# A change to a kernel

A Trainium2 kernel in raw Bass. Each change is traced through the code before it is run; then its result is given, and at the end why.

## The inputs

From the reference program:

~~~python
kernel_name = 'mk_lm_tower_d1_tok_ids256_r4_4aa2df'
~~~

The reference program's inputs, by name, type and shape:

~~~text
x: int32 [128, 128]
L0_tok_spans0: int32 [1024, 4]
L0_tok_spans1: int32 [1024, 4]
L0_tok_spans2: int32 [1024, 4]
L0_tok_emb_table: float32 [8000, 192]
L0_tok_w_down: float32 [192, 64]
L0_tok_b_down: float32 [64]
L0_tok_wc1: float32 [64, 256]
L0_tok_bc1: float32 [256]
L0_tok_wc2: float32 [256, 64]
L0_tok_bc2: float32 [64]
L0_attn_time_w: float32 [512]
L0_attn_time_mix_k: float32 [1, 1, 64]
L0_attn_time_mix_v: float32 [1, 1, 64]
L0_attn_time_mix_r: float32 [1, 1, 64]
L0_attn_Wk: float32 [64, 64]
L0_attn_Wv: float32 [64, 64]
L0_attn_Wr: float32 [64, 64]
L0_attn_Wo: float32 [64, 64]
L0_ffn_Wq_pk: float32 [64, 512]
L0_ffn_pk_keys: float32 [2, 64, 8, 32]
L0_ffn_Wq: float32 [64, 512]
L0_ffn_keys_table: float32 [32768, 64]
L0_ffn_values_table: float32 [32768, 64]
L0_ffn_Wo: float32 [512, 64]
~~~

## The kernel

This version passes the check below. Parts that the changes do not touch are left out, as marked.

~~~python
from contextlib import ExitStack
import concourse.bass as bass
from concourse import mybir
import numpy as np
F32 = mybir.dt.float32
# ... lines 6 to 11 stand in the diff
P = 128
B, T, C = 128, 128, 64
N_TOK = B * T
VOCAB, D_EMB = 8000, 192
N_SPAN, SPAN, ROUNDS = 1024, 4, 3
PAD = -100.0
EPS = 1e-5
HEADS, KEYS, TOPK = 8, 64, 16
NUM_KV = KEYS * KEYS
D_KEY = 32
TIME_LEN = 512
NEG = -3.0e38
MASKED = -1.0e30
BLOCK = 4
BT = BLOCK * T
UNITS = (B // BLOCK) * HEADS
CI, CJ = 16, 8
NI, NJ = KEYS // CI, KEYS // CJ
CHUNKS = NI * NJ
SLOTS = 2 * CHUNKS
SIDE0_ROWS, SIDE1_ROWS = 4 * CI, 4 * CJ
# ... lines 33 to 44 stand in the diff
PAIRS = sum(RUNS)
def wait(eng, sem, value):
    if isinstance(value, int) and value <= 0:
        return
    eng.wait_ge(sem, value)
def tower(nc, x, spans0, spans1, spans2, emb_table, w_down, b_down, wc1, bc1, wc2, bc2,
          time_w, mix_k, mix_v, mix_r, Wk, Wv, Wr, Wo, Wq_pk, pk_keys, Wq, keys_table,
          values_table, Wo_ffn, out):
    ctx = ExitStack()
    with ctx:
        def sb(name, shape, dt):
            return ctx.enter_context(nc.sbuf_tensor(name, shape, dt))
        def pb(name):
# ... lines 58 to 61 left out
            return nc.dram_tensor(name, shape, dt, kind="Internal").ap()
        buf_d = dram("buf_d", (N_TOK, C), F32)
        tgt_d = dram("tgt_d", (ROUNDS, N_SPAN), F32)
        tw_d = dram("tw_d", (2, T), F32)
        tab_d = dram("tab_d", (HEADS, P, CHUNKS, P), F32)
        rows_d = dram("rows_d", (UNITS, 2 * SIDE_ROWS, BT), BF16)
        kv_d = dram("kv_d", (UNITS, P, BT), F32)
        h1_d = dram("h1_d", (B, T, C), F32)
        xn_d = dram("xn_d", (B, C, T), F32)
        combo_s = sb("combo_s", [P, 2 * CHUNKS * BT // 2], F32)
        table_s = sb("table_s", [P, 2 * CHUNKS * P], F32)
        hot_s = sb("hot_s", [P, 2 * HEADS * KEYS * TOPK // 2], F32)
        parts_s = sb("parts_s", [P, HEADS * 2 * SIDE_ROWS // 2], F32)
# ... lines 75 to 81 stand in the diff
        parts1 = parts.rearrange("p (h s r) -> p h s r", h=HEADS, s=2)[:, :, 1, :].rearrange(
            "p h (g q i) -> p h g q i", g=NJ, q=4)
        rowsT = rowsT_s[:, :].bitcast(BF16)
        emb_t = combo_s[:, 0:4 * 4 * D_EMB].rearrange("p (k j d) -> p k j d", k=4, j=4)
        eT1 = combo_s[:, 4096:4096 + 4 * P]
        eT2 = combo_s[:, 5120:5120 + 4 * P]
        src_t = combo_s[:, 8192:8192 + 2048].rearrange("p (g s d) -> p g s d", g=8, s=SPAN)
        mean_t = combo_s[:, 10240:10240 + 512].rearrange("p (g d) -> p g d", g=8)
        meanT = combo_s[:, 10752:10752 + 1024]
        hidT = combo_s[:, 11776:11776 + 2048].rearrange("p (m n) -> p m n", m=2)
        comp_t = combo_s[:, 13824:13824 + 512].rearrange("p (g d) -> p g d", g=8)
        tgt_row = hot_s[:, 0:ROUNDS * N_SPAN].rearrange("p (r n) -> p r n", r=ROUNDS)
        later = hot_s[:, 3072:3072 + 1024]
        same = parts_s[:, 0:1024]
        junk = parts_s[:, 1024:2048]
        id_f = sb("id_f", [P, P], F32)
        id_b = sb("id_b", [P, P], BF16)
        flip = combo_s[:, 14336:14336 + P]
        triT = sb("triT", [P, P], F32)
        toepT = sb("toepT", [P, P], F32)
        toep_raw = combo_s[:, 14464:14464 + P]
        toep_mid = combo_s[:, 14592:14592 + P]
# ... lines 104 to 111 stand in the diff
        wd2 = combo_s[:, 14784:14784 + C]
        wc1_t = combo_s[:, 14848:14848 + 256]
        wc2_t = combo_s[:, 15104:15104 + 128].rearrange("p (m n) -> p m n", m=2)
        ones_r = combo_s[:, 15232:15232 + P]
        bc2_t = combo_s[:, 15360:15360 + C]
        pkq = table_s[:, 0:512]
        keys_t = table_s[:, 512:1024]
        pkqT = table_s[:, 1024:1280].rearrange("p (k c) -> p k c", k=4)
        keysT = table_s[:, 1280:1536].rearrange("p (k c) -> p k c", k=4)
        rowbuf = table_s[:, 0:N_TOK * C // P]
        w_mix = sb("w_mix", [P, 3 * C], F32)
        mixes = sb("mixes", [P, 4], F32)
        wo_a = sb("wo_a", [C, C], F32)
        pk_m = sb("pk_m", [C, 2 * HEADS * KEYS], F32)
# ... lines 126 to 130 left out
        ids_u = combo_s[:, 15808:15808 + P].bitcast(U32)
# ... lines 132 to 134 left out
        sp_u = combo_s[:, 16224:16224 + 96].bitcast(U32).rearrange("p (r m s) -> p r m s", r=ROUNDS, m=8)
# ... lines 136 to 138 left out
        tg_u = sb("tg_u", [P, ROUNDS, 8], U32)
# ... lines 140 to 150 left out
        xxT = sb("xxT", [P, T], F32)
        k_e = sb("k_e", [P, C], F32)
        k_c = sb("k_c", [P, C], F32)
        kv_t = sb("kv_t", [P, C], F32)
        e_r = sb("e_r", [P, C], F32)
        den = sb("den", [P, C], F32)
        rden = sb("rden", [P, C], F32)
        rwkv = sb("rwkv", [P, C], F32)
        rwT = sb("rwT", [C, T], F32)
        h1 = sb("h1", [P, C], F32)
        xn = sb("xn", [P, C], F32)
        xnT = sb("xnT", [C, T], F32)
# ... lines 163 to 170 stand in the diff
        expd = sb("expd", [P, HEADS, PAIRS], F32)
        top_a = sb("top_a", [P, HEADS, 8], F32)
        top_b = sb("top_b", [P, HEADS, 8], F32)
# ... lines 174 to 180 stand in the diff
        h1_c = sb("h1_c", [P, C], F32)
        qT = sb("qT", [C, 4, T], F32)
        att = sb("att", [P, 4, T], F32)
        attT = sb("attT", [P, 4, T], F32)
        vo = sb("vo", [P, 4, C], F32)
        nmax = sb("nmax", [P, 4], F32)
        asum = sb("asum", [P, 4], F32)
        rsum = sb("rsum", [P, 4], F32)
        res = sb("res", [P, C], F32)
        PS = [pb("ps_s0"), pb("ps_s1")]
        PD = [pb("ps_d0"), pb("ps_d1")]
        PO = pb("ps_o")
        XA = pb("ps_a")
        XC = pb("ps_c")
        XO = pb("ps_x")
        XAb = XA[:, :].bitcast(BF16)
        names = """loads_w loads_p loads_q loads_x loads_sp emb_in0 emb_in1 emb_in2 emb_in3 emb_tr
        emb_c1 emb_c2 emb_mm emb_out consts ids_ok sp_ok span_ok tw_w tw_in tgt_w
        tgt_in dup_ok buf_w src_in0 src_in1 masked summed mean_ok mean_tr mean_c hid_mm hid_ok comp_mm
        comp_ok scat_ok prep_step pk_tr pk_c pk_step pk_ok mix_ok toep_tr toep_c toep_mm toep_ok
# ... lines 201 to 209 stand in the diff
        block = ctx.enter_context(nc.Block())
        sp_src = [s.rearrange("(p g) s -> p g s", g=8) for s in (spans0, spans1, spans2)]
        keys_v = keys_table.rearrange("(h g j i2 i) d -> h j i g i2 d", h=HEADS, g=NJ, j=CJ, i2=NI)
        vals_v = values_table.rearrange("(h g j i2 i) d -> h j i g i2 d", h=HEADS, g=NJ, j=CJ, i2=NI)
        @block.sync
        def _(sp):
            sp.dma_start(ids_i, x).then_inc(S["loads_x"], 16)
            for r in range(ROUNDS):
                sp.dma_start(sp_i[:, r], sp_src[r]).then_inc(S["loads_sp"], 16)
            sp.dma_start(wd1, w_down[0:P, :]).then_inc(S["loads_w"], 16)
            sp.dma_start(wd2[0:C], w_down[P:D_EMB, :]).then_inc(S["loads_w"], 16)
            sp.dma_start(wd2[C:C + 1], b_down[None, :]).then_inc(S["loads_w"], 16)
# ... lines 222 to 225 left out
            for lo in (0, C):
                for n, w in enumerate((Wk, Wv, Wr)):
                    sp.dma_start(w_mix[lo:lo + C, n * C:(n + 1) * C], w).then_inc(S["loads_q"], 16)
                for n, m in enumerate((mix_k, mix_v, mix_r)):
                    with nc.allow_non_contiguous_dma(reason="64 channel weights, once"):
# ... lines 231 to 249 left out
            for r in range(ROUNDS):
                sp.dma_start(tgt_row[:, r], tgt_d[r:r + 1, :].to_broadcast([P, N_SPAN])).then_inc(
# ... lines 252 to 267 left out
            def load_unit(u, head, k, done, rows):
                wait(sp, S["pv_done"], done)
                sp.wait_ge(S["rows_w"], rows)
                for g in range(NI):
                    src = rows_d[u, g * SIDE0_ROWS:(g + 1) * SIDE0_ROWS, :]
                    dst = combo[0:SIDE0_ROWS, k].rearrange("p (gj gi) t -> p gj gi t", gi=NI)[:, :, g, :]
                    sp.dma_start(dst, src[:, None, :].to_broadcast([SIDE0_ROWS, NJ, BT])).then_inc(
                        S[f"combo_in{k}"], 16)
                for g in range(NJ):
                    src = rows_d[u, SIDE_ROWS + g * SIDE1_ROWS:SIDE_ROWS + (g + 1) * SIDE1_ROWS, :]
                    sp.dma_start(combo[SIDE0_ROWS:ROWS, k, g * NI:(g + 1) * NI, :],
                                 src[:, None, :].to_broadcast([SIDE1_ROWS, NI, BT])).then_inc(
# ... lines 280 to 285 left out
            def window(t, F, Tl, Bb, Cc, first=False, opening=False, last=False):
# ... lines 287 to 296 left out
                if Cc:
                    wait(sp, S["res_ok"], 2 * c)
                    for k in range(2):
                        sp.wait_ge(S[f"kv_w{k}"], 8 * (2 * t - 8) if Bb else 8 * UNITS)
                    sp.dma_start(kv_c[:, :, :], kv_d[bass.ds((tb - 2) * HEADS, HEADS), :, bass.ds(tq * T, T)].rearrange(
                        "h p t -> p h t")).then_inc(S["c_in"], 16)
                    sp.wait_ge(S["h1_w"], 16 * (c + 1))
                    sp.wait_ge(S["xn_w"], 16 * (c + 1))
                    sp.dma_start(h1_c[:, :], h1_d[bass.ds(c, 1)].rearrange("a t c -> (a t) c")).then_inc(S["c_in"], 16)
                    sp.dma_start(xnT_c[:, :], xn_d[bass.ds(c, 1)].rearrange("a c t -> (a c) t")).then_inc(S["c_in"], 16)
# ... lines 307 to 317 left out
                if Tl:
                    sp.wait_ge(S["rows_c"], 4 * (t + 1))
                    dst = rows_d[bass.ds(tb * HEADS, HEADS), :, bass.ds(tq * T, T)].rearrange(
                        "h (k p) t -> p (h k) t", p=P)
                    sp.dma_start(dst, rowsT.rearrange("p (k t) -> p k t", t=T)).then_inc(S["rows_w"], 16)
# ... lines 323 to 336 left out
            sp.wait_ge(S["rows_w"], 16 * B)
# ... lines 338 to 340 left out
        def _(pool):
            g = nc.gpsimd
            cs = S["consts"]
            g.memset(id_f[:, :], 0.0).then_inc(cs, 1)
            g.memset(id_b[:, :], 0.0).then_inc(cs, 1)
            g.memset(flip, 0.0).then_inc(cs, 1)
            g.memset(triT[:, :], 1.0).then_inc(cs, 1)
            g.memset(causal[:, :], 0.0).then_inc(cs, 1)
            g.memset(sel_s[:, :], 0.0).then_inc(cs, 1)
            g.memset(sel_d[:, :], 0.0).then_inc(cs, 1)
            g.memset(half[:, :], -0.5).then_inc(cs, 1)
            g.memset(junk[:, 0:T], 0.0).then_inc(cs, 1)
            g.memset(ones_r, 1.0).then_inc(cs, 1)
            g.memset(xxT[:, :], 0.0).then_inc(cs, 1)
            for n, m in enumerate((eT2[C:C + 1], meanT[C:C + 1])):
# ... lines 356 to 364 stand in the diff
            pool.wait_ge(cs, 16)
            for m, base, step, op, fill in ((id_f[:, :], 0, -1, ALU.not_equal, 1.0),
                                            (id_b[:, :], 0, -1, ALU.not_equal, 1.0),
                                            (flip, -(P - 1), 1, ALU.not_equal, 1.0)):
                g.affine_select(out=m, in_=m, pattern=[[step, P]], compare_op=op, fill=fill, base=base,
                                channel_multiplier=1).then_inc(cs, 1)
            g.affine_select(out=triT[:, :], in_=triT[:, :], pattern=[[1, P]], compare_op=ALU.is_ge,
                            fill=0.0, base=0, channel_multiplier=-1).then_inc(cs, 1)
            g.affine_select(out=causal[:, :], in_=causal[:, :], pattern=[[-1, P]], compare_op=ALU.is_ge,
                            fill=MASKED, base=0, channel_multiplier=1).then_inc(cs, 1)
            n = 21
            for m, s0, s1 in ((sel_s, (0, CI, 2 * CI), (SIDE0_ROWS, SIDE0_ROWS + CJ, SIDE0_ROWS + 2 * CJ)),
                              (sel_d, (3 * CI,), (SIDE0_ROWS + 3 * CJ,))):
                v = m[:, :].rearrange("r (j i) -> r j i", i=CI)
                for base, pat in [(s, [[0, CJ], [-1, CI]]) for s in s0] + [(s, [[-1, CJ], [0, CI]]) for s in s1]:
                    pool.wait_ge(cs, n)
                    g.affine_select(out=v, in_=v, pattern=pat, compare_op=ALU.not_equal, fill=1.0,
                                    base=-base, channel_multiplier=1).then_inc(cs, 1)
                    n += 1
            pool.wait_ge(S["ids_ok"], 1)
            for n in range(P // 4):
                wait(pool, S["emb_tr"], n - 3)
# ... lines 387 to 417 left out
            def tail(s, t):
                if s == 6:
                    pool.wait_ge(S["shift_ok"], t + 1)
                    wait(pool, S["low_ok"], 2 * t)
                    g.tensor_tensor(resid[:, 0], sim[:, 0], shift0[:, :, None].to_broadcast([P, HEADS, KEYS]),
                                    ALU.subtract).then_inc(S["shifted_ok"], 1)
                    g.tensor_tensor(resid[:, 1], sim[:, 1], top[:, 1, :, 0:1].to_broadcast([P, HEADS, KEYS]),
                                    ALU.subtract).then_inc(S["shifted_ok"], 1)
                if s in (10, 15):
                    if s == 10:
                        pool.wait_ge(S["high_ok"], 2 * (t + 1))
                    else:
                        pool.wait_ge(S["mid_ok"], 2 * (t + 1))
                    for side, pt in enumerate((parts0, parts1)):
                        v = resid[:, side].rearrange("p h (g i) -> p h g i", i=(CI, CJ)[side])
                        if s == 10:
                            g.tensor_tensor(v, v, pt[:, :, :, 0, :], ALU.subtract).then_inc(S["resid_ok"], 1)
# ... lines 435 to 454 stand in the diff
                        tail(s, t)
                    if F:
                        front(s, t + 1)
            run_windows(pool, window)
        @block.tensor
        def _(pe):
            mm, tr = nc.tensor.matmul, nc.tensor.transpose
            def fence(column):
                mm(column, id_b[:, :], id_b[:, 0:1], start=True, stop=True)
            pe.wait_ge(S["consts"], 29)
            pe.wait_ge(S["loads_w"], 48)
            pe.wait_ge(S["loads_q"], 18 * 16)
# ... lines 467 to 471 left out
            for n in range(2 * HEADS):
                wait(pe, S["pk_step"], n)
                k, r = n // 4, (n % 4) * D_KEY
                last = mm(PD[n // HEADS][0:C, (n % HEADS) * KEYS:(n % HEADS + 1) * KEYS],
# ... lines 476 to 500 left out
            for n in range(2 * ROUNDS):
# ... lines 502 to 511 left out
                wait(pe, S["comp_ok"], n)
# ... lines 513 to 519 left out
            def chunk_scores(s, w):
# ... lines 521 to 523 left out
                wait(pe, S["exp_ready"], SLOTS * w + s - 1)
                mm(PS[e][:, :], sel_s[:, :], combo[0:ROWS, k, c, :], start=True, stop=True).then_inc(
                    S["scores_ready"], 1)
            def chunk_test(s, w):
                k, c = s // CHUNKS, s % CHUNKS
                wait(pe, S["weights_ready"], SLOTS * w + s - 1)
                mm(PD[s % 2][:, :], sel_d[:, :], combo[0:ROWS, k, c, :], start=True, stop=True).then_inc(
                    S["test_ready"], 1)
            def chunk_sum(s, w):
                w, s = (w, s) if s >= 0 else (w - 1, s + SLOTS)
                k, c = s // CHUNKS, s % CHUNKS
                if c == 0:
                    wait(pe, S["kv_ready"], 2 * w + k)
                pe.wait_ge(S["weights_ready"], SLOTS * w + s + 1)
                mm(PO[:, :], table[:, k, c, :], W[:, s % 4, :], start=c == 0, stop=c == CHUNKS - 1).then_inc(
                    S["pv_done"], 1)
            def front(s, b):
                if s == 5:
                    pe.wait_ge(S["xn2_ok"], b + 1)
                    wait(pe, S["sim1_ok"], b)
                    wait(pe, S["rows_c"], 4 * b - 4)
# ... lines 545 to 566 left out
                if s == 29:
                    pe.wait_ge(S["xnT_ok"], b + 1)
                    fence(XA[:, 0:1])
                    mm(XA[:, :], xnT[:, :], pk_m[:, 0:512], start=True, stop=True).then_inc(S["sim0_mm"], 1)
                if s == 31:
                    pe.wait_ge(S["sim0_ok"], b + 1)
                    fence(XA[:, 0:1])
                    mm(XA[:, :], xnT[:, :], pk_m[:, 512:1024], start=True, stop=True).then_inc(S["sim1_mm"], 1)
            def tail(s, t, F):
                if s in (34, 36, 38, 40):
                    n = (s - 34) // 2
                    if n == 0:
                        pe.wait_ge(S["tree0_step"], TREE * (t + 1))
                        pe.wait_ge(S["tree1_step"], TREE * (t + 1))
                        pe.wait_ge(S["low_ok"], 2 * (t + 1))
                        if F:
                            pe.wait_ge(S["sim1_ok"], t + 2)
                    else:
                        pe.wait_ge(S["rows_c"], 4 * t + n)
                    fence(XA[:, 0:1])
                    for j in range(8):
                        m = 8 * n + j
# ... lines 589 to 595 stand in the diff
                            pe.wait_ge(S["c_in"], 48 * (c + 1))
                        wait(pe, S["attT_ok"], n)
                        fence(XC[:, 0:1])
                        for h in range(4):
                            last = mm(XC[0:C, h * T:(h + 1) * T], wq_t[:, (4 * hg + h) * C:(4 * hg + h + 1) * C],
                                      xnT_c[:, :], start=True, stop=True)
                        last.then_inc(S["q_mm"], 1)
                    if s == base + 2:
                        pe.wait_ge(S["q_ok"], n + 1)
                        wait(pe, S["vo_ok"], n)
                        wait(pe, S["res_ok"], n)
                        fence(XC[:, 0:1])
                        for h in range(4):
                            last = mm(XC[:, h * T:(h + 1) * T], qT[:, h, :], kv_c[0:C, 4 * hg + h, :],
                                      start=True, stop=True)
                        last.then_inc(S["att_mm"], 1)
                        for h in range(4):
                            last = mm(XO[:, h * C:(h + 1) * C], kv_c[C:P, 4 * hg + h, :], wo_f[C:P, 4 * hg + h, :],
                                      start=True, stop=True)
                        last.then_inc(S["vo_mm"], 1)
                    if s == base + 10:
# ... lines 617 to 621 left out
                    if s == base + 12:
# ... lines 623 to 629 left out
            def window(t, F, Tl, Bb, Cc, first=False, opening=False, last=False):
                w = t - 4
                for s in range(SLOTS):
                    if Bb:
# ... lines 634 to 636 left out
                        elif not last:
# ... lines 638 to 655 left out
        def _(act):
# ... lines 657 to 682 left out
            def chunk_exp(s, w):
                act.wait_ge(S["scores_ready"], SLOTS * w + s + 1)
                wait(act, S["weights_ready"], SLOTS * w + s - 1)
                a(E[:, s % 2, :], PS[s % 2][:, :], ACT.Exp).then_inc(S["exp_ready"], 1)
            def unit_out(k, w):
                act.wait_ge(S["pv_done"], SLOTS * w + CHUNKS * (k + 1))
                wait(act, S[f"kv_w{k}"], 16 * w)
                a(kv_out[:, k, :], PO[:, :], ACT.Copy).then_inc(S["kv_ready"], 1)
            def front(s, b):
                if s == 6:
                    act.wait_ge(S["xn2_tr"], b + 1)
                    a(xxT[0:C, :], XA[0:C, 0:P], ACT.Copy).then_inc(S["xxT_ok"], 1)
                    a(xxT[C:P, 1:T], XA[C:P, 0:T - 1], ACT.Copy).then_inc(S["xxT_ok"], 1)
                if s == 10:
                    act.wait_ge(S["kclip_ok"], b + 1)
                    a(e_r[:, :], XA[:, 128:192], ACT.Exp, scale=-1.0).then_inc(S["er_ok"], 1)
                    a(k_e[:, :], k_c[:, :], ACT.Exp).then_inc(S["k_ok"], 1)
                if s == 19:
                    act.wait_ge(S["rw_tr"], b + 1)
                    a(rwT[:, :], XA[0:C, 320:448], ACT.Copy).then_inc(S["rwT_ok"], 1)
                if s == 28:
# ... lines 704 to 710 stand in the diff
                        a(sim[:, side], XA[:, :].rearrange("p (h k) -> p h k", h=HEADS), ACT.Copy).then_inc(
                            S[f"sim{side}_ok"], 1)
                if s == 53:
                    act.wait_ge(S["gap_ok"], b + 1)
                    a(expd[:, :, :], expd[:, :, :], ACT.Exp).then_inc(S["expd_ok"], 1)
            def tail(s, t):
                if s == 4:
                    act.wait_ge(S["z_ok"], t + 1)
                    a(lnz[:, :], zsum[:, :], ACT.Ln).then_inc(S["lnz_ok"], 1)
                if s in (10, 18):
                    if s == 10:
                        act.wait_ge(S["shifted_ok"], 2 * (t + 1))
                        wait(act, S["rows_tr"], 4 * t)
                    else:
                        act.wait_ge(S["resid_ok"], 2 * (t + 1))
                    part = (s - 10) // 8
                    for side, pt in enumerate((parts0, parts1)):
                        a(pt[:, :, :, part, :], resid[:, side].rearrange("p h (g i) -> p h g i", i=(CI, CJ)[side]),
                          ACT.Copy).then_inc(S[("high_ok", "mid_ok")[part]], 1)
                if s in (35, 37, 39, 41):
                    n = (s - 35) // 2
                    act.wait_ge(S["rows_tr"], 4 * t + n + 1)
                    if n == 0:
# ... lines 734 to 740 stand in the diff
                        a(qT[:, :, :], XC[0:C, :].rearrange("p (h t) -> p h t", h=4), ACT.Copy).then_inc(S["q_ok"], 1)
                    if s == base + 3:
                        act.wait_ge(S["vo_mm"], n + 1)
                        wait(act, S["o_mm"], n)
                        a(vo[:, :, :], XO[:, 0:256].rearrange("p (h d) -> p h d", h=4), ACT.Copy).then_inc(
                            S["vo_ok"], 1)
                    if s == base + 6:
                        act.wait_ge(S["nmax_ok"], n + 1)
                        for h in range(4):
                            a(att[:, h, :], att[:, h, :], ACT.Exp, bias=nmax[:, h:h + 1],
                              accum_out=asum[:, h:h + 1]).then_inc(S["aexp_ok"], 1)
                    if s == base + 9:
# ... lines 753 to 755 left out
                    if s == base + 11:
# ... lines 757 to 778 left out
        def _(dve):
# ... lines 780 to 789 left out
            def from_end(f, n, size):
                step(v.tensor_scalar(n, f, 0.0, float(size), ALU.is_lt, ALU.mult))
                step(v.tensor_tensor(f, f, n, ALU.add))
            dve.wait_ge(S["loads_x"], 16)
            step(v.tensor_copy(ids_f, ids_i))
            step(v.tensor_scalar(ids_n, ids_f, PAD, -PAD, ALU.is_equal, ALU.mult))
            step(v.tensor_tensor(ids_f, ids_f, ids_n, ALU.add))
# ... lines 797 to 801 left out
            step(v.tensor_reduce(tg_f[:, :, :], sp_f[:, :, :, :], AX.X, ALU.max))
            step(v.tensor_scalar(tg_f[:, :, :], tg_f[:, :, :], 1.0, None, ALU.add))
            from_end(tg_f[:, :, :], tg_n[:, :, :], N_TOK)
            step(v.tensor_scalar(tg_n[:, :, :], tg_f[:, :, :], 0.0, 1.0e6, ALU.is_lt, ALU.mult))
            v.tensor_tensor(tg_f[:, :, :], tg_f[:, :, :], tg_n[:, :, :], ALU.add).then_inc(S["sp_ok"], 1)
            step(v.tensor_scalar(sp_m[:, :, :, :], sp_f[:, :, :, :], PAD, None, ALU.not_equal))
            step(v.tensor_reduce(n_in[:, :, :], sp_m[:, :, :, :], AX.X, ALU.add))
            step(v.tensor_scalar(n_in[:, :, :], n_in[:, :, :], 1.0, None, ALU.max))
            step(v.reciprocal(n_in[:, :, :], n_in[:, :, :]))
            step(v.tensor_tensor(sp_f[:, :, :, :], sp_f[:, :, :, :], sp_m[:, :, :, :], ALU.mult))
# ... lines 812 to 820 left out
            step(v.tensor_scalar(mixes[C:P, 0:3], mixes[C:P, 0:3], -1.0, 1.0, ALU.mult, ALU.add))
            for n in range(3):
                v.tensor_scalar(w_mix[:, n * C:(n + 1) * C], w_mix[:, n * C:(n + 1) * C], mixes[:, n:n + 1],
                                None, ALU.mult).then_inc(S["mix_ok"], 1)
            dve.wait_ge(S["tgt_in"], 48)
            for r in range(ROUNDS):
                for m in range(8):
                    step(v.tensor_scalar(same, tgt_row[:, r], tg_f[:, r, m:m + 1], None, ALU.is_equal))
                    step(v.scalar_tensor_tensor(junk, later, float(m), same, op0=ALU.is_gt, op1=ALU.mult,
                                                accum_out=dup[:, r, m:m + 1]))
            step(v.tensor_scalar(dup[:, :, :], dup[:, :, :], 0.0, 1.0e6, ALU.is_gt, ALU.mult))
            step(v.tensor_tensor(tg_f[:, :, :], tg_f[:, :, :], dup[:, :, :], ALU.add))
            v.tensor_copy(tg_u[:, :, :], tg_f[:, :, :]).then_inc(S["dup_ok"], 1)
            for n in range(2 * ROUNDS):
# ... lines 835 to 838 left out
                v.tensor_tensor(src, src, sp_m[:, r, g, :, None].to_broadcast([P, 4, SPAN, C]),
                                ALU.mult).then_inc(S["masked"], 1)
                dve.wait_ge(S["masked"], n + 1)
                v.tensor_tensor(src[:, :, 0:2], src[:, :, 0:2], src[:, :, 2:4], ALU.add).then_inc(S["summed"], 1)
                dve.wait_ge(S["summed"], 2 * n + 1)
                v.tensor_tensor(mean, src[:, :, 0], src[:, :, 1], ALU.add).then_inc(S["summed"], 1)
                dve.wait_ge(S["summed"], 2 * n + 2)
                v.tensor_tensor(mean, mean, n_in[:, r, g, None].to_broadcast([P, 4, C]), ALU.mult).then_inc(
                    S["mean_ok"], 1)
                dve.wait_ge(S["comp_mm"], n + 1)
                wait(dve, S["scat_ok"], 128 * r)
                v.tensor_copy(comp_t[:, g], XO[:, hf * 256:(hf + 1) * 256].rearrange(
                    "p (g d) -> p g d", g=4)).then_inc(S["comp_ok"], 1)
            def chunk_mask(s, w):
                dve.wait_ge(S["exp_ready"], SLOTS * w + s + 1)
# ... lines 854 to 860 stand in the diff
                    v.bn_stats(stats[:, :], h0[:, :]).then_inc(S["stat1_ok"], 1)
                if s == 1:
                    dve.wait_ge(S["stat1_ok"], b + 1)
                    fence()
                    v.bn_aggr(mv[:, :], stats[:, :]).then_inc(S["var1_ok"], 1)
                    dve.wait_ge(S["var1_ok"], b + 1)
                    v.tensor_scalar(vareps[:, :], mv[:, 1:2], EPS, None, ALU.add).then_inc(S["ve1_ok"], 1)
                if s == 3:
                    dve.wait_ge(S["rstd1_ok"], b + 1)
                    wait(dve, S["xn2_tr"], b)
                    v.tensor_scalar(xn2[:, :, :], h0[:, None, :].to_broadcast([P, 2, C]), mv[:, 0:1], rstd[:, :],
                                    ALU.subtract, ALU.mult).then_inc(S["xn2_ok"], 1)
# ... lines 873 to 875 left out
                if s == 11:
                    dve.wait_ge(S["k_ok"], b + 1)
                    v.tensor_tensor(kv_t[:, :], k_e[:, :], XA[:, C:2 * C], ALU.mult).then_inc(S["kv_ok"], 1)
                if s == 14:
                    dve.wait_ge(S["scan_mm"], b + 1)
                    dve.wait_ge(S["er_ok"], b + 1)
                    v.scalar_tensor_tensor(den[:, :], e_r[:, :], 1.0, XA[:, 192:256], op0=ALU.add,
                                           op1=ALU.mult).then_inc(S["den_ok"], 1)
# ... lines 884 to 886 left out
                if s == 16:
                    dve.wait_ge(S["rden_ok"], b + 1)
                    v.tensor_tensor(rwkv[:, :], rden[:, :], XA[:, 256:320], ALU.mult).then_inc(S["rwkv_ok"], 1)
                if s == 21:
                    dve.wait_ge(S["proj_mm"], b + 1)
                    wait(dve, S["h1_w"], 16 * b)
                    v.tensor_tensor(h1[:, :], h0[:, :], XA[:, 448:512], ALU.add).then_inc(S["h1_ok"], 1)
# ... lines 894 to 896 left out
                if s == 23:
# ... lines 898 to 901 left out
                    v.tensor_scalar(vareps[:, :], mv[:, 1:2], EPS, None, ALU.add).then_inc(S["ve2_ok"], 1)
                if s == 25:
                    dve.wait_ge(S["rstd2_ok"], b + 1)
                    v.tensor_scalar(xn[:, :], h1[:, :], mv[:, 0:1], rstd[:, :], ALU.subtract, ALU.mult).then_inc(
                        S["xn_ok"], 1)
                if 31 <= s <= 49:
                    k = s - 31
                    if k == 0:
                        dve.wait_ge(S["sim0_ok"], b + 1)
                        wait(dve, S["shifted_ok"], 2 * b)
                    if k == 2:
                        dve.wait_ge(S["sim1_ok"], b + 1)
                    if k == 1:
                        wait(dve, S["low_ok"], 2 * b)
                    if k > 0:
                        dve.wait_ge(S["topk_step"], 19 * b + k)
                    fence()
                    for g, st in ((k - 3, 3), (k - 2, 2), (k - 1, 1), (k, 0)):
                        if not 0 <= g < 2 * HEADS:
                            continue
                        side, h = g // HEADS, g % HEADS
                        if st == 0:
                            last = v.max(top[:, side, h, 0:8], sim[:, side, h, :])
                        if st == 1:
                            v.max_index(idx[:, side, h, 0:8], top[:, side, h, 0:8], sim[:, side, h, :])
                            last = v.match_replace(simr[:, side, h, :], top[:, side, h, 0:8], sim[:, side, h, :], NEG)
                        if st == 2:
                            last = v.max(top[:, side, h, 8:16], simr[:, side, h, :])
                        if st == 3:
                            last = v.max_index(idx[:, side, h, 8:16], top[:, side, h, 8:16], simr[:, side, h, :])
                    last.then_inc(S["topk_step"], 1)
                if s in (49, 50):
                    v0, v1 = top[:, 0], top[:, 1]
                    if s == 49:
                        dve.wait_ge(S["topk_step"], 19 * (b + 1))
                        for r_ in range(3):
# ... lines 938 to 944 stand in the diff
                                            v0[:, :, r_:r_ + 1].to_broadcast([P, HEADS, RUNS[r_]]),
                                            v1[:, :, 0:RUNS[r_]], ALU.add)
                        v.tensor_tensor(cand[:, :, STARTS[5]:STARTS[8]].rearrange("p h (a b) -> p h a b", b=2),
                                        v0[:, :, 5:8, None].to_broadcast([P, HEADS, 3, 2]),
                                        v1[:, :, None, 0:2].to_broadcast([P, HEADS, 3, 2]), ALU.add)
                        v.tensor_tensor(cand[:, :, STARTS[8]:], v0[:, :, 8:16],
                                        v1[:, :, 0:1].to_broadcast([P, HEADS, 8]), ALU.add).then_inc(S["cand_ok"], 1)
                if 51 <= s <= 61:
                    k = s - 51
                    if k == 0:
                        dve.wait_ge(S["cand_ok"], b + 1)
                        v.tensor_tensor(expd[:, :, :], cand[:, :, :], cand[:, :, 0:1].to_broadcast([P, HEADS, PAIRS]),
                                        ALU.subtract).then_inc(S["gap_ok"], 1)
                    else:
                        dve.wait_ge(S["stair_step"], 11 * b + k)
                        fence()
                    for h, st in ((k - 3, 3), (k - 2, 2), (k - 1, 1), (k, 0)):
                        if not 0 <= h < HEADS:
                            continue
                        if st == 0:
                            last = v.max(top_a[:, h, :], cand[:, h, :])
                        if st == 1:
                            last = v.match_replace(candr[:, h, :], top_a[:, h, :], cand[:, h, :], NEG)
                        if st == 2:
                            last = v.max(top_b[:, h, :], candr[:, h, :])
                        if st == 3:
                            last = v.match_replace(picked[:, h, :], top_b[:, h, :], candr[:, h, :], NEG)
                    last.then_inc(S["stair_step"], 1)
                if s == 62:
                    dve.wait_ge(S["stair_step"], 11 * (b + 1))
                    v.tensor_scalar(picked[:, :, :], picked[:, :, :], NEG / 2, None, ALU.is_lt).then_inc(
                        S["picked_ok"], 1)
                if s == 63:
                    dve.wait_ge(S["picked_ok"], b + 1)
                    dve.wait_ge(S["expd_ok"], b + 1)
                    v.tensor_tensor(expd[:, :, :], expd[:, :, :], picked[:, :, :], ALU.mult).then_inc(
                        S["weighed_ok"], 1)
            def tail(s, t):
# ... lines 983 to 1044 stand in the diff
                        wait(dve, S["att_tr"], n)
                        v.scalar_tensor_tensor(att[:, :, :], XC[:, :].rearrange("p (h t) -> p h t", h=4), C ** -0.5,
                                               causal[:, None, :].to_broadcast([P, 4, T]), op0=ALU.mult,
                                               op1=ALU.add).then_inc(S["masked_ok"], 1)
                    if s == base + 4:
                        dve.wait_ge(S["masked_ok"], n + 1)
                        v.tensor_reduce(nmax[:, :], att[:, :, :], AX.X, ALU.max, negate=True).then_inc(
                            S["nmax_ok"], 1)
                    if s == base + 7:
                        dve.wait_ge(S["aexp_ok"], 4 * (n + 1))
                        v.reciprocal(rsum[:, :], asum[:, :]).then_inc(S["rsum_ok"], 1)
                    if s == base + 13:
                        dve.wait_ge(S["o_mm"], n + 1)
                        if hg == 0:
                            wait(dve, S["out_w"], 16 * c)
                        else:
                            dve.wait_ge(S["res_ok"], n)
                        v.tensor_tensor(res[:, :], (h1_c, res)[hg][:, :], XO[:, 256:256 + C], ALU.add).then_inc(
# ... lines 1063 to 1111 left out
~~~

## The check

Each version is built for the chip and then run in the instruction-level simulator with its race detector on. The run must end, and the outputs must be finite and agree with the reference within bounds. A version can fail by a data race, a semaphore race, a deadlock, NaN or inf, wrong values, a read of memory that it has not written, or a refusal by the build. The simulator fills memory that was never written with NaN and refuses most reads of bytes that still belong to an earlier tile.

## Change 1, to the kernel above

~~~diff
--- before.py
+++ after.py
@@ -6,6 +6,7 @@
 BF16 = mybir.dt.bfloat16
 I32 = mybir.dt.int32
 U32 = mybir.dt.uint32
+U16 = mybir.dt.uint16
 ALU = mybir.AluOpType
 ACT = mybir.ActivationFunctionType
 AX = mybir.AxisListType
@@ -33,12 +34,11 @@
 ROWS = SIDE0_ROWS + SIDE1_ROWS
 SIDE_ROWS = 4 * KEYS
 HOT_SLOTS = (2, 3, 4, 5, 6, 7, 7, 8, 9, 9, 10, 11, 12, 13, 14, 15)
-POOL_WEIGHS = (16, 17, 18, 25)
-DVE_WEIGHS = HEADS - len(POOL_WEIGHS)
+CODE = 32
 TREE = 7
-TREE_SLOTS = {20: ((0, 0),), 21: ((0, 1),), 22: ((0, 2),), 23: ((0, 3),), 24: ((0, 4),), 25: ((0, 5),),
-              26: ((0, 6),), 27: ((1, 0),), 28: ((1, 1),), 29: ((1, 2), (1, 3)), 30: ((1, 4),),
-              31: ((1, 5),), 32: ((1, 6),)}
+TREE_SLOTS = {20: ((1, 0),), 21: ((1, 1),), 22: ((1, 2),), 23: ((1, 3),), 24: ((1, 4),), 25: ((1, 5),),
+              26: ((1, 6),), 27: ((0, 0),), 28: ((0, 1),), 29: ((0, 2), (0, 3)), 30: ((0, 4),),
+              31: ((0, 5),), 32: ((0, 6),)}
 LOAD_UNIT = 16 * (NI + NJ + 1)
 RUNS = [TOPK // (a + 1) for a in range(TOPK)]
 STARTS = [sum(RUNS[:a]) for a in range(TOPK)]
@@ -75,7 +75,7 @@
         rowsT_s = sb("rowsT_s", [P, 32 * P // 2], F32)
         combo = combo_s[:, :].bitcast(BF16).rearrange("p (k c t) -> p k c t", k=2, c=CHUNKS)
         table = table_s[:, :].rearrange("p (k c d) -> p k c d", k=2, c=CHUNKS)
-        hot = hot_s[:, :].bitcast(BF16).rearrange("p (s h i a) -> p s h i a", s=2, h=HEADS, i=KEYS)
+        hot = hot_s[:, :].bitcast(U16).rearrange("p (s h i a) -> p s h i a", s=2, h=HEADS, i=KEYS)
         parts = parts_s[:, :].bitcast(BF16)
         parts0 = parts.rearrange("p (h s r) -> p h s r", h=HEADS, s=2)[:, :, 0, :].rearrange(
             "p h (g q i) -> p h g q i", g=NI, q=4)
@@ -104,8 +104,8 @@
         causal = sb("causal", [P, P], F32)
         sel_s = sb("sel_s", [ROWS, P], BF16)
         sel_d = sb("sel_d", [ROWS, P], BF16)
-        key_no = sb("key_no", [P, KEYS, TOPK], BF16)
-        rank_w = sb("rank_w", [P, TOPK], BF16)
+        key_code = sb("key_code", [P, KEYS, TOPK], U16)
+        rank_no = sb("rank_no", [P, TOPK], U16)
         half = sb("half", [P, 1], F32)
         fence_t = sb("fence_t", [P, 2], F32)
         wd1 = combo_s[:, 14720:14720 + C]
@@ -163,8 +163,8 @@
         sim = sb("sim", [P, 2, HEADS, KEYS], F32)
         simr = sb("simr", [P, 2, HEADS, KEYS], F32)
         top = sb("top", [P, 2, HEADS, TOPK], F32)
-        idx = sb("idx", [P, 2, HEADS, TOPK], U32)
-        idx_b = sb("idx_b", [P, 2, HEADS, TOPK], BF16)
+        idx = sb("idx", [P, 2, HEADS, TOPK], U16)
+        code = sb("code", [P, 2, HEADS, TOPK], U16)
         cand = sb("cand", [P, HEADS, PAIRS], F32)
         candr = sb("candr", [P, HEADS, PAIRS], F32)
         picked = cand
@@ -174,7 +174,7 @@
         zsum = sb("zsum", [P, HEADS], F32)
         lnz = sb("lnz", [P, HEADS], F32)
         shift0 = sb("shift0", [P, HEADS], F32)
-        count = sb("count", [P, HEADS, TOPK], BF16)
+        count = sb("count", [P, HEADS, TOPK], F32)
         resid = simr
         kv_c = sb("kv_c", [P, HEADS, T], F32)
         xnT_c = sb("xnT_c", [C, T], F32)
@@ -201,9 +201,9 @@
         tab_w combo_in0 combo_in1 scores_ready test_ready exp_ready weights_ready pv_done kv_ready kv_w0 kv_w1
         h0_in var1_ok rstd1_ok xn2_ok xn2_tr xxT_ok kvr_mm kclip_ok er_ok k_ok kv_ok scan_mm den_ok
         rden_ok rwkv_ok rw_tr rwT_ok proj_mm h1_ok stat1_ok stat2_ok var2_ok rstd2_ok xn_ok xn_tr xnT_ok h1_w xn_w
-        sim0_mm sim0_ok sim1_mm sim1_ok topk_step idxb_ok cand_ok gap_ok expd_ok stair_step
+        sim0_mm sim0_ok sim1_mm sim1_ok topk_step code_step cand_ok gap_ok expd_ok stair_step
         picked_ok weighed_ok z_ok lnz_ok shift_ok count_ok shifted_ok high_ok resid_ok mid_ok low_ok
-        hot0_ok hot1_ok weigh0_ok weigh1_ok weigh1_pool tree1_step tree0_step rows_tr rows_c rows_w c_in q_mm q_ok
+        hot0_ok hot1_ok tree1_step tree0_step rows_tr rows_c rows_w c_in q_mm q_ok
         att_mm vo_mm vo_ok masked_ok nmax_ok aexp_ok rsum_ok att_ok att_tr attT_ok o_mm res_ok out_w
         fence_v ve1_ok ve2_ok""".split()
         S = {n: sem(n) for n in names}
@@ -356,9 +356,9 @@
                 pool.wait_ge(cs, 11 + n)
                 g.memset(m, 1.0).then_inc(cs, 1)
             pool.wait_ge(cs, 13)
-            g.iota(key_no[:, :, :], [[1, KEYS], [0, TOPK]], base=0, channel_multiplier=0,
+            g.iota(key_code[:, :, :], [[CODE, KEYS], [0, TOPK]], base=0, channel_multiplier=0,
                    allow_small_or_imprecise_dtypes=True).then_inc(cs, 1)
-            g.iota(rank_w[:, :], [[-1, TOPK]], base=TOPK, channel_multiplier=0,
+            g.iota(rank_no[:, :], [[1, TOPK]], base=0, channel_multiplier=0,
                    allow_small_or_imprecise_dtypes=True).then_inc(cs, 1)
             g.iota(later, [[1, N_SPAN]], base=0, channel_multiplier=-8,
                    allow_small_or_imprecise_dtypes=True).then_inc(cs, 1)
@@ -435,20 +435,6 @@
                         else:
                             g.tensor_tensor(pt[:, :, :, 2, :], v, pt[:, :, :, 1, :], ALU.subtract).then_inc(
                                 S["low_ok"], 1)
-                if 5 <= s < 5 + HEADS:
-                    h = s - 5
-                    pool.wait_ge(S["hot0_ok"], HEADS * t + h + 1)
-                    if h == 0:
-                        pool.wait_ge(S["count_ok"], t + 1)
-                    g.tensor_tensor(hot[:, 0, h], hot[:, 0, h],
-                                    count[:, h, None, :].to_broadcast([P, KEYS, TOPK]), ALU.mult).then_inc(
-                        S["weigh0_ok"], 1)
-                if s in POOL_WEIGHS:
-                    h = DVE_WEIGHS + POOL_WEIGHS.index(s)
-                    pool.wait_ge(S["hot1_ok"], HEADS * t + h + 1)
-                    g.tensor_tensor(hot[:, 1, h], hot[:, 1, h],
-                                    rank_w[:, None, :].to_broadcast([P, KEYS, TOPK]), ALU.mult).then_inc(
-                        S["weigh1_pool"], 1)
             def window(t, F, Tl, Bb, Cc, first=False, opening=False, last=False):
                 for s in range(SLOTS):
                     if Tl:
@@ -589,7 +575,7 @@
                         last = tr(XAb[:, j * P:(j + 1) * P], parts[:, m * P:(m + 1) * P], id_b[:, :])
                     last.then_inc(S["rows_tr"], 1)
             def attend(s, c):
-                for hg, base in ((0, 38), (1, 50)):
+                for hg, base in ((1, 38), (1, 50)):
                     n = 2 * c + hg
                     if s == base:
                         if hg == 0:
@@ -704,7 +690,7 @@
                     act.wait_ge(S["xn_tr"], b + 1)
                     wait(act, S["xn_w"], 16 * b)
                     a(xnT[:, :], XA[0:C, 0:P], ACT.Copy).then_inc(S["xnT_ok"], 1)
-                for side, at in ((0, 30), (1, 32)):
+                for side, at in ((1, 30), (1, 32)):
                     if s == at:
                         act.wait_ge(S[f"sim{side}_mm"], b + 1)
                         wait(act, S["shifted_ok"], 2 * b)
@@ -734,7 +720,7 @@
                         wait(act, S["rows_w"], 16 * t)
                     a(rowsT[:, n * 1024:(n + 1) * 1024], XAb[:, :], ACT.Copy).then_inc(S["rows_c"], 1)
             def attend(s, c):
-                for hg, base in ((0, 38), (1, 50)):
+                for hg, base in ((1, 38), (1, 50)):
                     n = 2 * c + hg
                     if s == base + 1:
                         act.wait_ge(S["q_mm"], n + 1)
@@ -854,7 +840,7 @@
                 dve.wait_ge(S["test_ready"], SLOTS * w + s + 1)
                 wait(dve, S["pv_done"], SLOTS * w + s - 3)
                 v.scalar_tensor_tensor(W[:, s % 4, :], PD[s % 2][:, :], float(TOPK), E[:, s % 2, :],
-                                       op0=ALU.is_gt, op1=ALU.mult).then_inc(S["weights_ready"], 1)
+                                       op0=ALU.is_lt, op1=ALU.mult).then_inc(S["weights_ready"], 1)
             def front(s, b):
                 if s == 0:
                     dve.wait_ge(S["h0_in"], 16 * (b + 1))
@@ -938,7 +924,11 @@
                             v.tensor_tensor(cand[:, :, STARTS[r_]:STARTS[r_] + RUNS[r_]],
                                             v0[:, :, r_:r_ + 1].to_broadcast([P, HEADS, RUNS[r_]]),
                                             v1[:, :, 0:RUNS[r_]], ALU.add)
-                        v.tensor_copy(idx_b[:, :, :, :], idx[:, :, :, :]).then_inc(S["idxb_ok"], 1)
+                        v.tensor_scalar(code[:, 0], idx[:, 0], float(CODE), float(TOPK), ALU.mult,
+                                        ALU.add).then_inc(S["code_step"], 1)
+                        v.scalar_tensor_tensor(code[:, 1], idx[:, 1], float(CODE),
+                                               rank_no[:, None, :].to_broadcast([P, HEADS, TOPK]), op0=ALU.mult,
+                                               op1=ALU.add).then_inc(S["code_step"], 1)
                     else:
                         for r_ in (3, 4):
                             v.tensor_tensor(cand[:, :, STARTS[r_]:STARTS[r_] + RUNS[r_]],
@@ -983,62 +973,58 @@
                 if s == 1:
                     dve.wait_ge(S["weighed_ok"], t + 1)
                     v.tensor_reduce(zsum[:, :], expd[:, :, :], AX.X, ALU.add).then_inc(S["z_ok"], 1)
-                with nc.allow_low_precision(reason="counts up to 16 are exact in bf16"):
-                    if s == 2:
-                        for r_ in range(3):
-                            v.tensor_reduce(count[:, :, r_:r_ + 1], picked[:, :, STARTS[r_]:STARTS[r_] + RUNS[r_]],
-                                            AX.X, ALU.add)
-                    if s == 3:
-                        for r_ in (3, 4):
-                            v.tensor_reduce(count[:, :, r_:r_ + 1], picked[:, :, STARTS[r_]:STARTS[r_] + RUNS[r_]],
-                                            AX.X, ALU.add)
-                        v.tensor_reduce(count[:, :, 5:8], picked[:, :, STARTS[5]:STARTS[8]].rearrange(
-                            "p h (a b) -> p h a b", b=2), AX.X, ALU.add)
-                        v.tensor_copy(count[:, :, 8:16], picked[:, :, STARTS[8]:]).then_inc(S["count_ok"], 1)
+                if s == 2:
+                    for r_ in range(3):
+                        v.tensor_reduce(count[:, :, r_:r_ + 1], picked[:, :, STARTS[r_]:STARTS[r_] + RUNS[r_]],
+                                        AX.X, ALU.add)
+                if s == 3:
+                    for r_ in (3, 4):
+                        v.tensor_reduce(count[:, :, r_:r_ + 1], picked[:, :, STARTS[r_]:STARTS[r_] + RUNS[r_]],
+                                        AX.X, ALU.add)
+                    v.tensor_reduce(count[:, :, 5:8], picked[:, :, STARTS[5]:STARTS[8]].rearrange(
+                        "p h (a b) -> p h a b", b=2), AX.X, ALU.add)
+                    v.tensor_copy(count[:, :, 8:16], picked[:, :, STARTS[8]:]).then_inc(S["count_ok"], 1)
+                if s == 4:
+                    dve.wait_ge(S["count_ok"], t + 1)
+                    dve.wait_ge(S["code_step"], 3 * t + 2)
+                    v.scalar_tensor_tensor(code[:, 0], count[:, :, :], -1.0, code[:, 0], op0=ALU.mult,
+                                           op1=ALU.add).then_inc(S["code_step"], 1)
                 if s == 5:
                     dve.wait_ge(S["lnz_ok"], t + 1)
                     v.tensor_tensor(shift0[:, :], top[:, 0, :, 0], lnz[:, :], ALU.add).then_inc(S["shift_ok"], 1)
                 for m in range(2 * HEADS):
                     if s != HOT_SLOTS[m]:
                         continue
-                    side, h = m // HEADS, m % HEADS
+                    side, h = 1 - m // HEADS, m % HEADS
                     if m == 0:
-                        dve.wait_ge(S["idxb_ok"], t + 1)
+                        dve.wait_ge(S["code_step"], 3 * t + 2)
+                        wait(dve, S["tree1_step"], TREE * t)
+                    if m == HEADS:
+                        dve.wait_ge(S["code_step"], 3 * t + 3)
                         wait(dve, S["tree0_step"], TREE * t)
-                    v.tensor_tensor(hot[:, side, h], idx_b[:, side, h, None, :].to_broadcast(
-                        [P, KEYS, TOPK]), key_no[:, :, :], ALU.is_equal).then_inc(S[f"hot{side}_ok"], 1)
-                if 16 <= s < 16 + DVE_WEIGHS:
-                    h = s - 16
-                    dve.wait_ge(S["hot1_ok"], HEADS * t + h + 1)
-                    v.tensor_tensor(hot[:, 1, h], hot[:, 1, h],
-                                    rank_w[:, None, :].to_broadcast([P, KEYS, TOPK]), ALU.mult).then_inc(
-                        S["weigh1_ok"], 1)
+                    v.tensor_tensor(hot[:, side, h], code[:, side, h, None, :].to_broadcast([P, KEYS, TOPK]),
+                                    key_code[:, :, :], ALU.bitwise_xor).then_inc(S[f"hot{side}_ok"], 1)
                 for side, at in TREE_SLOTS.get(s, ()):
                     st = S[f"tree{side}_step"]
                     if at < 4:
-                        if side == 0:
-                            dve.wait_ge(S["weigh0_ok"], HEADS * t + 2 * at + 2)
-                        elif 2 * at < DVE_WEIGHS:
-                            dve.wait_ge(S["weigh1_ok"], DVE_WEIGHS * t + 2 * at + 2)
-                        else:
-                            dve.wait_ge(S["weigh1_pool"], (HEADS - DVE_WEIGHS) * t + 2 * at + 2 - DVE_WEIGHS)
+                        dve.wait_ge(S[f"hot{side}_ok"], HEADS * t + 2 * at + 2)
                         x_ = hot[:, side, 2 * at:2 * at + 2]
-                        v.tensor_tensor(x_[:, :, :, 0:8], x_[:, :, :, 0:8], x_[:, :, :, 8:16], ALU.add).then_inc(st, 1)
+                        v.tensor_tensor(x_[:, :, :, 0:8], x_[:, :, :, 0:8], x_[:, :, :, 8:16], ALU.min).then_inc(st, 1)
                     elif at < 6:
                         n = (4, 2)[at - 4]
                         dve.wait_ge(st, TREE * t + at)
                         x_ = hot[:, side]
                         v.tensor_tensor(x_[:, :, :, 0:n], x_[:, :, :, 0:n], x_[:, :, :, n:2 * n],
-                                        ALU.add).then_inc(st, 1)
+                                        ALU.min).then_inc(st, 1)
                     else:
                         dve.wait_ge(st, TREE * t + at)
                         wait(dve, S["rows_tr"], 4 * t)
                         pt, n = ((parts0, CI), (parts1, CJ))[side]
                         x_ = hot[:, side].rearrange("p h (g i) a -> p h g i a", i=n)
                         v.tensor_tensor(pt[:, :, :, 3, :], x_[:, :, :, :, 0], x_[:, :, :, :, 1],
-                                        ALU.add).then_inc(st, 1)
+                                        ALU.min).then_inc(st, 1)
             def attend(s, c):
-                for hg, base in ((0, 38), (1, 50)):
+                for hg, base in ((1, 38), (1, 50)):
                     n = 2 * c + hg
                     if s == base + 3:
                         dve.wait_ge(S["att_mm"], n + 1)
~~~

### Trace

1. Hunks in order.
- Dtypes: `U16` is added.
- Constants: `POOL_WEIGHS` and `DVE_WEIGHS` go, `CODE = 32` comes. `TREE_SLOTS` now runs side 1 at slots 20-26 and side 0 at 27-32.
- `hot` becomes a U16 view of `hot_s`.
- `key_no`/`rank_w` (BF16) become `key_code`/`rank_no` (U16), the same bytes.
- `idx` goes from U32 to U16; `idx_b` becomes `code` (U16); `count` goes from BF16 to F32.
- Semaphores: `idxb_ok`, `weigh0_ok`, `weigh1_ok`, `weigh1_pool` go; `code_step` comes.
- Pool: two iotas change, and the weighing blocks go from `tail`.
- PE `attend`: `((0, 38), (1, 50))` becomes `((1, 38), (1, 50))`.
- ACT `front`: `((0, 30), (1, 32))` becomes `((1, 30), (1, 32))`.
- ACT `attend`: the same change as in PE.
- DVE `chunk_mask`: `is_gt` becomes `is_lt`.
- DVE `front` at 49: the copy becomes two code instructions.
- DVE `tail`: count in fp32, a code update at s == 4, xor for is_equal, min for add, weighing gone.
- DVE `attend`: the same loop change.

2. Encoding. `code[:, 0]` is 32*idx+16, at most 63*32+16 = 2032; s == 4 subtracts count, leaving 16-count in the low bits. `code[:, 1]` is 32*idx+rank, rank 0 to 15. `key_code` is 32*key. Is the xor then 32*(idx^key)+low? Yes, since low is at most 16. On a match the min gives 16-count or rank; with no match it is at least 32. `sel_d` adds the part-3 rows of both sides, so the sum is below 16 exactly when rank < count. `is_lt` against `float(TOPK)` agrees. A bf16 part may round large values but keeps them at 32 or more, and values to 16 are exact. Arithmetic through the fp32 ALU is exact at this size, and the Trainium skill's raw-bit text makes a uint16 xor exact on the lane. The encoding holds.

3. `code_step` counts. Per block there are two increments at slot 49 and one at tail slot 4, so three. At t = 0 the s == 2 wait is for 2, s == 4 waits for 2 and makes it 3, and m == HEADS (slot 9) waits for 3. At t = 1 the values are 5, 5, 6. All increments come from DVE. The counts agree.

4. Removed waits. `weigh*` waits were in Pool `tail` and the tree; the tree now waits on `hot{side}_ok` at 8t+2at+2. Side 1 hots take slots 2 to 9 and its tree starts at 20; side 0 hots end at slot 15 and its tree starts at 27. At m == 0 the wait is on `tree1_step` 7t, at m == HEADS on `tree0_step` 7t. The printed order holds.

5. Names and first writes. `key_code` and `rank_no` are written by Pool iotas that keep their `cs` increments, so `pool.wait_ge(cs, 16)` and PE's 29 still count the same. `idx` is written by `max_index` before `topk_step` reaches 19(b+1), which slot 49 waits for. `code[:, 1]` reads `idx[:, 1]` and `rank_no`, both written. Nothing printed refers to `idx_b` or `rank_w` any more. Space: `idx` loses 512 bytes, `count` gains 256, so there is no growth. Whether a U16 `max_index` output is accepted, the Trainium skill does not say.

6. ACT `front`, b = 0. Question: who now copies side 0? The loop body for `(1, 30)` runs `act.wait_ge(S[f"sim{side}_mm"], b + 1)`, that is `sim1_mm` >= 1, at slot 30. PE raises `sim0_mm` at slot 29. At slot 31 PE runs `pe.wait_ge(S["sim0_ok"], b + 1)`, that is `sim0_ok` >= 1, and only after it issues the matmul with `.then_inc(S["sim1_mm"], 1)`.

7. Who raises `sim0_ok`? The printed producer is `S[f"sim{side}_ok"]` in this very ACT loop, and with side 1 on both trips it names `sim1_ok` twice. So `sim0_ok` stays 0. PE stands at slot 31 for `sim0_ok` >= 1. ACT stands at slot 30 for `sim1_mm` >= 1, which PE would raise after its wait. Each waits on the other. DVE joins them at slot 31, where k == 0 does `dve.wait_ge(S["sim0_ok"], b + 1)`.

8. Could ACT be released some other way? The second wait, `shifted_ok` 0, is skipped by `wait`. `sim1_mm` has one printed increment, in the `s == 31` branch of PE `front`. Engine queues run their streams in order, so PE cannot pass its semaphore wait to reach that matmul. ACT lines 657 to 682 are left out, but they come before `front`, and nothing printed there or elsewhere raises `sim0_ok`. The stall occurs in the first front block, with certainty on any schedule.

9. Attend, for completeness, c = 0. `n = 2 * c + hg` is 1 on both trips. At slot 38 PE does `wait(pe, S["attT_ok"], n)` for 1, and hg == 0 never holds, so `pe.wait_ge(S["c_in"], 48 * (c + 1))` is skipped. ACT at 39 asks `q_mm` >= 2 and DVE at 41 asks `att_mm` >= 2, while PE has issued no attention matmul. The `attT_ok` producer lies in left-out lines, but the att values that it must come from need DVE's slot 41 step, which cannot start. A second circular wait, and a lost `c_in` order, but both come blocks later than step 7.

10. Anything earlier? Before slot 30 of the first front the changed code that runs is Pool's two iotas, on U16 tiles written once; `later` and the rest are untouched. No unordered pair shows in those. The chunk work of `chunk_mask` belongs to later windows. A refusal by the build over the U16 forms is possible only if some operand rule forbids them, and the pages give none.

11. Weighing. The data change (xor, min, threshold) traces as sound. The certain fault met first is the ACT/PE cycle over `sim0_ok` and `sim1_mm` in block 0, ahead of the attend cycle. The forecast is that the run stops with engines waiting on each other; a build refusal is a small remaining possibility.

Verdict before the run: it deadlocks (chance of passing: 2 in 100).

### Result

The version deadlocked.

~~~text
DeadlockException: Deadlock detected!
simulate(): machine quiescent with 37 timeline(s) still parked — deadlock:
  core 0 I-1014: parked on SemWait { wait: SyncWait { sync_type: semaphore, id: 175, ant_name: Some("h1_ok"), wait_mode: sem_ge_imm, wait_value: Some(2), wait_reg: None }, receive_overhead_ns: 0 }
  core 0 I-12485: parked on SemWait { wait: SyncWait { sync_type: semaphore, id: 186, ant_name: Some("sim0_ok"), wait_mode: sem_ge_imm, wait_value: Some(1), wait_reg: None }, receive_overhead_ns: 7 }
  core 0 I-3142: parked on SemWait { wait: SyncWait { sync_type: semaphore, id: 230, ant_name: Some("ve1_ok"), wait_mode: sem_ge_imm, wait_value: Some(2), wait_reg: None }, receive_overhead_ns: 35 }
[cut]
~~~

## Trying a fix

Steps 6 and 7 found this fault: I-12485 is parked on `sim0_ok` at wait value 1, the missing ACT increment. The `h1_ok` and `ve1_ok` lines, each at 2, are likely block-1 waiters held behind it. Step 9's three `attend` headers have the same slip.

~~~diff
--- before.py
+++ after.py
@@ -576,5 +576,5 @@
                     last.then_inc(S["rows_tr"], 1)
             def attend(s, c):
-                for hg, base in ((1, 38), (1, 50)):
+                for hg, base in ((0, 38), (1, 50)):
                     n = 2 * c + hg
                     if s == base:
@@ -691,5 +691,5 @@
                     wait(act, S["xn_w"], 16 * b)
                     a(xnT[:, :], XA[0:C, 0:P], ACT.Copy).then_inc(S["xnT_ok"], 1)
-                for side, at in ((1, 30), (1, 32)):
+                for side, at in ((0, 30), (1, 32)):
                     if s == at:
                         act.wait_ge(S[f"sim{side}_mm"], b + 1)
@@ -721,5 +721,5 @@
                     a(rowsT[:, n * 1024:(n + 1) * 1024], XAb[:, :], ACT.Copy).then_inc(S["rows_c"], 1)
             def attend(s, c):
-                for hg, base in ((1, 38), (1, 50)):
+                for hg, base in ((0, 38), (1, 50)):
                     n = 2 * c + hg
                     if s == base + 1:
@@ -1025,5 +1025,5 @@
                                         ALU.min).then_inc(st, 1)
             def attend(s, c):
-                for hg, base in ((1, 38), (1, 50)):
+                for hg, base in ((0, 38), (1, 50)):
                     n = 2 * c + hg
                     if s == base + 3:
~~~

ACT copies side 0 at slot 30, raises `sim0_ok`, and PE can issue the matmul behind `sim1_mm`. The `attend` loops again give n = 2c and 2c + 1 and wait for `c_in`. No tile or count is added. The remaining risk is in code that the stall kept from running: U16 `max_index`, xor and min, and the order of `code` and `hot`. The counts 3t + 2 and 3t + 3 hold, so a pass is likely. Chance of passing: 90 in 100.

The patched version passed the check.

The pass confirms the four hunks together: block 0 gets past `sim0_ok`, and the recoding agrees with the reference within bounds (the patched version was not run on a chip). The patch cures the fault and gives up neither an overlap nor any part of the recoding. No run tested the three `attend` hunks apart from the ACT `front` hunk, so the code argues for each one singly. That the `h1_ok` and `ve1_ok` waiters belong to block 1 rests on left-out lines.

## Why change 1 failed

The rule comes from the code: each wait needs enough increments to reach its value, and none of those may be placed behind the wait. Before the change, the pair `(0, 30)` gave ACT a first trip whose wait PE's slot 29 satisfies and whose increment PE's slot 31 needs. The Trainium skill's page on hangs lists an unsatisfiable set of semaphore waits as a cause, so a chip would hang too (not run).

The trace in hindsight. The forecast was right, by the right cause. Steps 6 to 8 decided it, and they hold.

Recounted: `code[:, 0]` reaches 63*32+16 = 2032, the `code_step` waits are 2, 2, 3 at t = 0 and 5, 5, 6 at t = 1, and `n` is 1 on both attend trips at c = 0. Step 4 has two slips, neither of which touches the verdict. `HOT_SLOTS` puts side 1's eight hots (m 0 to 7) in slots 2 to 8, not 2 to 9, and side 0's begin at slot 9. Also, the `weigh*` waits stood only in the DVE tree: Pool's removed blocks waited on `hot0_ok`, `hot1_ok` and `count_ok`, and raised `weigh0_ok` and `weigh1_pool`.

Step 9 leaned on left-out lines for the `attT_ok` producer, and step 8 on lines 657 to 682 of ACT. The attend cycle was not seen in a run, since the first stall came before it. The patched version has neither cycle. Its pass settles, for the check, the doubt over a U16 `max_index` output and the recoding of steps 2 to 5; for the chip it settles nothing.

To carry over. When a loop's tuple of semaphore indices changes, list for every index that dropped out, or that now stands twice, who still increments its semaphores and who still waits on them, on each engine.
